# A change to a kernel

A Trainium2 kernel in Tile for eight cores. Each change is traced through the code before it is run; then its result is given, and at the end why.

## The inputs

From the reference program:

~~~python
kernel_name = 'mk_conv_preact_d1_conv_nhwc1024_a5e183'
_drawn_inputs = setup_float32
def setup_float32(seed: int = 0):
    np.random.seed(seed)
    _w = jnp.asarray
    def _rec_inputs():
        import jax
        import jax.numpy as jnp
        _gk = jax.random.key(0)
        x = -0.0002928 + 1 * jax.random.normal(jax.random.fold_in(_gk, 1), (2, 16, 128, 1024), jnp.float32)
        return x
    x = _rec_inputs()
    def _L0_conv_setup():
        import jax, jax.numpy as jnp
        import numpy as np
        EMBED_DIM = 1024
        NUM_HEADS = 16
        LB_HEADS = 8
        LA_HEADS = 8
        HEAD_DIM = EMBED_DIM // NUM_HEADS
        def _masked_attention(xf, Wq, Wk, Wv, lookahead):
            q = jnp.einsum('bnd,hed->bhne', xf, Wq)
            k = jnp.einsum('bnd,hed->bhne', xf, Wk)
            v = jnp.einsum('bnd,hed->bhne', xf, Wv)
            scale = 1.0 / jnp.sqrt(jnp.asarray(q.shape[-1], q.dtype))
            s = jnp.einsum('bhqe,bhke->bhqk', q, k) * scale
            n = s.shape[-1]
            i = jnp.arange(n)
            mask = i[:, None] <= i[None, :] if lookahead else i[:, None] >= i[None, :]
            s = jnp.where(mask, s, jnp.finfo(s.dtype).min)
            p = jax.nn.softmax(s, axis=-1)
            return jnp.einsum('bhqk,bhke->bhqe', p, v)
        key = jax.random.key(0)
        ks = jax.random.split(key, 8)
        B, T, F, D = (2, 16, 128, EMBED_DIM)
        def xavier(k, shape):
            fan_out, fan_in = (shape[-2], shape[-1])
            lim = float(np.sqrt(6.0 / (fan_in + fan_out)))
            return jax.random.uniform(k, shape, jnp.float32, -lim, lim)
        return {'x': jax.random.normal(ks[0], (B, T, F, D), jnp.float32), 'Wq_lb': xavier(ks[1], (LB_HEADS, HEAD_DIM, D)), 'Wk_lb': xavier(ks[2], (LB_HEADS, HEAD_DIM, D)), 'Wv_lb': xavier(ks[3], (LB_HEADS, HEAD_DIM, D)), 'Wq_la': xavier(ks[4], (LA_HEADS, HEAD_DIM, D)), 'Wk_la': xavier(ks[5], (LA_HEADS, HEAD_DIM, D)), 'Wv_la': xavier(ks[6], (LA_HEADS, HEAD_DIM, D)), 'Wo': xavier(ks[7], (D, D))}
    _L0_conv_all = _L0_conv_setup()
    _L0_conv_in = {k: v for k, v in _L0_conv_all.items() if k in ('Wq_lb', 'Wk_lb', 'Wv_lb', 'Wq_la', 'Wk_la', 'Wv_la', 'Wo', )}
    del _L0_conv_all
    return {
        "x": x,
        "L0_conv_Wq_lb": _L0_conv_in["Wq_lb"],
        "L0_conv_Wk_lb": _L0_conv_in["Wk_lb"],
        "L0_conv_Wv_lb": _L0_conv_in["Wv_lb"],
        "L0_conv_Wq_la": _L0_conv_in["Wq_la"],
        "L0_conv_Wk_la": _L0_conv_in["Wk_la"],
        "L0_conv_Wv_la": _L0_conv_in["Wv_la"],
        "L0_conv_Wo": _L0_conv_in["Wo"],
    }
def setup_float32(seed=0):
    import zlib
    import numpy as np
    out = dict(_drawn_inputs(seed))
    spreads = {}
    factors = {}
    for name, (base, spread) in spreads.items():
        noise = np.random.default_rng([zlib.crc32(name.encode()), seed]).standard_normal(out[name].shape)
        drawn = base * np.exp(spread * noise) if base else spread * noise
        out[name] = jnp.asarray(drawn.astype(out[name].dtype))
    for name, factor in factors.items():
        out[name] = (out[name] * factor).astype(out[name].dtype)
    return out
def setup_inputs():
    return {k: jnp.asarray(v).astype(jnp.bfloat16) for k, v in setup_float32(0).items()}
~~~

## The kernel

This version passes the check below.

~~~python
from collections import deque
from concourse import bass, mybir
from concourse.masks import make_identity
BF = mybir.dt.bfloat16
F32 = mybir.dt.float32
ACT = mybir.ActivationFunctionType
OP = mybir.AluOpType
ENG = mybir.EngineType
GROUPS = [list(range(8))]
SIDES = ("lb", "la")
NS = 896
def input_shard_spec():
    spec = {"x": ("core_a", None, None, None)}
    for w in ("Wq", "Wk", "Wv"):
        for side in SIDES:
            spec[f"L0_conv_{w}_{side}"] = (("core_b", "hbm"), None, None)
    return spec
class Filler:
    def __init__(self):
        self.items = deque()
        self.cost = 0.0
    def add(self, name, gen, cost, front=False):
        item = [name, gen, cost]
        (self.items.appendleft if front else self.items.append)(item)
        self.cost += cost
    def _step(self):
        item = self.items[0]
        try:
            c = next(item[1])
            item[2] -= c
            self.cost -= c
            return c
        except StopIteration:
            self.cost -= item[2]
            self.items.popleft()
            return 0.0
    def pull(self, budget):
        while budget > 0 and self.items:
            budget -= self._step()
    def require(self, name):
        while any(i[0] == name for i in self.items):
            self._step()
def kernel(tc, ins, outs):
    nc = tc.nc
    x = ins["x"]
    out = outs[0]
    xf = x[0].rearrange("t p d -> (t p) d")
    with (
        tc.sbuf_pool(name="const", bufs=1) as const,
        tc.sbuf_pool(name="big", bufs=1) as big,
        tc.sbuf_pool(name="work", bufs=1) as work,
        tc.psum_pool(name="ps", bufs=1) as ps,
    ):
        def w2(name):
            return ins[f"L0_conv_{name}"].rearrange("h e d -> (h e) d")
        wT = {}
        def load_w(w, t):
            wT[w, t] = big.tile([128, 8, 128], BF, name=f"{w}{t}")
            nc.sync.dma_start_transpose(out=wT[w, t][:], in_=w2(f"{w}_{SIDES[t]}"))
        xT = [big.tile([128, 2048], BF, name=f"xT{c}") for c in range(8)]
        def load_x(c):
            nc.sync.dma_start_transpose(out=xT[c][:], in_=xf[:, 128 * c : 128 * c + 128])
        load_x(0)
        load_x(1)
        load_w("Wk", 0)
        load_w("Wq", 0)
        for c in range(2, 8):
            load_x(c)
        for w, t in (("Wv", 0), ("Wk", 1), ("Wq", 1), ("Wv", 1)):
            load_w(w, t)
        woT = big.tile([128, 8, 1024], BF, name="woT")
        nc.sync.dma_start_transpose(out=woT[:], in_=ins["L0_conv_Wo"][:, :])
        xres = big.tile([128, 2, 4, 512], BF, name="xres")
        pid = nc.sync.partition_id()
        for t in range(2):
            for hh in range(2):
                src = x[0, bass.ds((pid % 4) * 2 + (8 * t + hh), 1), :, :]
                for n in range(2):
                    p0 = 64 * n + 32 * hh
                    nc.sync.dma_start(
                        out=xres[p0 : p0 + 32, t, :, :],
                        in_=src[:, :, 512 * n : 512 * n + 512].rearrange("o (g j) f -> j (o g) f", g=4),
                    )
        ident = const.tile([128, 128], BF, name="ident")
        make_identity(nc, ident[:])
        gA_ = const.tile([128, 128], F32, name="gA_")
        gB_ = const.tile([128, 128], F32, name="gB_")
        for m, v in ((gA_, NS / 2048.0 / 32.0), (gB_, 1.0 / (2048.0 * 32.0))):
            nc.vector.memset(m[:], 0.0)
            for g in range(4):
                nc.vector.memset(m[32 * g : 32 * g + 32, 32 * g : 32 * g + 32], v)
        epsv = const.tile([128, 2], F32, name="epsv")
        nc.vector.memset(epsv[:], 0.0)
        nc.vector.memset(epsv[:, 1:2], 1e-5)
        mhalf = const.tile([128, 1], F32, name="mhalf")
        nc.vector.memset(mhalf[:], -0.5)
        vv = [[big.tile([128, 2, 65], BF, name=f"v{t}_{i}") for i in range(16)] for t in range(2)]
        for t in range(2):
            for i in range(16):
                nc.gpsimd.memset(vv[t][i][:, :, 64:65], 1.0)
        kT = [big.tile([128, 2048], BF, name=f"kT{t}") for t in range(2)]
        qT = [big.tile([128, 2048], BF, name=f"qT{t}") for t in range(2)]
        sA = [ps.tile([128, 2, 512], F32, name="s", bufs=2) for _ in range(2)]
        oA = [ps.tile([128, 512], F32, name="o", bufs=2) for _ in range(2)]
        gA = ps.tile([128, 512], F32, name="g", bufs=2)
        stat = ps.tile([128, 8, 2], F32, name="g", bufs=2)
        accs = [sA[0][:, 0, :], sA[0][:, 1, :], sA[1][:, 0, :], sA[1][:, 1, :], oA[0][:], oA[1][:], gA[:]]
        jobs = [("Wk", 0), ("Wq", 0), ("Wk", 1), ("Wq", 1), ("Wk", 2), ("Wq", 2), ("Wk", 3)]
        junk = work.tile([128, 2048 - NS], BF, name="junk")
        gs = [work.tile([128, 3], F32, name=f"gs{c}") for c in range(8)]
        def normalise(c):
            nc.vector.tensor_scalar(
                out=xT[c][:], in0=xT[c][:], scalar1=gs[c][:, 0:1], scalar2=gs[c][:, 2:3],
                op0=OP.subtract, op1=OP.mult,
            )
        def kq(c):
            for (w, n), acc in zip(jobs, accs):
                nc.tensor.matmul(
                    acc, wT[w, 0][:, c, :], xT[c][:, 512 * n : 512 * n + 512], start=c == 0, stop=c == 7
                )
        with tc.manual_schedule(engines={ENG.PE, ENG.DVE, ENG.Activation}):
            for c in range(8):
                st = work.tile([128, 2, 6], F32, name="st", bufs=3)
                mv = work.tile([128, 2], F32, name="mv", bufs=3)
                sm = work.tile([128, 2], F32, name="sm", bufs=3)
                nc.scalar.activation(junk[:], xT[c][:, NS:], ACT.Square, accum_out=sm[:, 1:2])
                nc.scalar.activation(junk[:], xT[c][:, NS:], ACT.Identity, accum_out=sm[:, 0:1])
                for i in range(2):
                    nc.vector.bn_stats(out=st[:, i, :], in_=xT[c][:, NS // 2 * i : NS // 2 * (i + 1)])
                nc.vector.bn_aggr(out=mv[:], in_=st[:])
                nc.vector.scalar_tensor_tensor(
                    out=mv[:, 1:2], in0=mv[:, 0:1], scalar=mv[:, 0:1], in1=mv[:, 1:2], op0=OP.mult, op1=OP.add
                )
                nc.tensor.matmul(stat[:, c, :], gA_[:], mv[:], start=True, stop=False)
                nc.tensor.matmul(stat[:, c, :], gB_[:], sm[:], start=False, stop=True)
                if c:
                    normalise(c - 1)
                    kq(c - 1)
                nc.vector.tensor_tensor(out=gs[c][:, 0:2], in0=stat[:, c, :], in1=epsv[:], op=OP.add)
                nc.vector.scalar_tensor_tensor(
                    out=gs[c][:, 1:2], in0=gs[c][:, 0:1], scalar=gs[c][:, 0:1], in1=gs[c][:, 1:2],
                    op0=OP.mult, op1=OP.subtract, reverse1=True,
                )
                nc.gpsimd.tensor_tensor(out=gs[c][:, 2:3], in0=gs[c][:, 1:2], in1=mhalf[:], op=OP.pow)
            normalise(7)
            kq(7)
            for i, ((w, n), acc) in enumerate(zip(jobs, accs)):
                dst = (kT if w == "Wk" else qT)[0][:, 512 * n : 512 * n + 512]
                if i % 2 == 0:
                    nc.scalar.copy(dst, acc)
                else:
                    nc.vector.tensor_copy(dst, acc)
        MM = 0.265
        def project(w, t, n):
            acc = ps.tile([128, 512], F32, name="g", bufs=2)
            for c in range(8):
                nc.tensor.matmul(
                    acc[:], wT[w, t][:, c, :], xT[c][:, 512 * n : 512 * n + 512], start=c == 0, stop=c == 7
                )
                if c == 7:
                    nc.vector.tensor_copy((kT if w == "Wk" else qT)[t][:, 512 * n : 512 * n + 512], acc[:])
                yield MM
        def project_v(t, n):
            for i in range(4 * n, 4 * n + 4):
                acc = ps.tile([128, 512], F32, name="g", bufs=2)
                for c in range(8):
                    nc.tensor.matmul(
                        acc[:, 0:128], xT[c][:, 128 * i : 128 * i + 128], wT["Wv", t][:, c, :],
                        start=c == 0, stop=c == 7,
                    )
                    if c == 7:
                        nc.vector.tensor_copy(
                            vv[t][i][:, :, 0:64], acc[:, 0:128].rearrange("p (h e) -> p h e", h=2)
                        )
                    yield MM / 4
        oT = {}
        recv = {}
        send = {}
        def output(cc, sem, t, qc):
            acc = ps.tile([128, 512], F32, name="g", bufs=2)
            for k in range(8):
                for n in range(2):
                    nc.tensor.matmul(
                        acc[64 * n : 64 * n + 64, :], oT[t, qc][:, k, :, :].rearrange("p h j -> p (h j)"),
                        woT[:, k, 512 * n : 512 * n + 512], start=k == 0, stop=k == 7, skip_group_check=True,
                    )
                if k == 7:
                    nc.vector.tensor_tensor(
                        out=send[t, qc][:], in0=acc[:], in1=xres[:, t, qc, :], op=OP.add,
                    )
                    gather(cc, sem, t, qc)
                yield MM
        def gather(cc, sem, t, qc):
            r = recv[t, qc]
            n = cc.remote_dma_broadcast_einops(r[:], send[t, qc][:], remote_sem=sem, repeat="R p f -> S p R f")
            cc.wait_inc(sem, n, acquire=[r[:]])
            for b in range(2):
                o5 = out[b, 8 * t : 8 * t + 8, 32 * qc : 32 * qc + 32, :].rearrange(
                    "(c h) j (n f) -> n h j c f", h=2, n=2
                )
                for n in range(2):
                    for hh in range(2):
                        p0 = 64 * n + 32 * hh
                        nc.sync.dma_start(out=o5[n, hh], in_=r[p0 : p0 + 32, 4 * b : 4 * b + 4, :])
        rec = big.tile([128, 8, 2, 4], F32, name="rec")
        def tiles_of(t, qc):
            rng = {}
            for i in range(4):
                rng[i] = (128 * i, 512) if t == 0 else (0, 128 * i + 128)
            order = (0, 1, 3, 2) if t == 0 else (3, 2, 0, 1)
            a, b, c, d = order
            full = range(0, 4 * qc) if t == 0 else range(4 * qc + 4, 16)
            tiles = [[(kt, 0, 512, 0)] for kt in full]
            tiles.append([(4 * qc + a, *rng[a], 0)])
            wb = rng[b][1] - rng[b][0]
            tiles.append([(4 * qc + b, *rng[b], 0), (4 * qc + c, *rng[c], wb)])
            tiles.append([(4 * qc + d, *rng[d], 0)])
            return tiles
        def scores(t, qc, tile_):
            s = ps.tile([128, 2, 512], F32, name="s", bufs=2)
            width = 0
            for kt, lo, hi, col in tile_:
                for h in range(2):
                    nc.tensor.matmul(
                        s[:, h, col : col + hi - lo],
                        kT[t][64 * h : 64 * h + 64, 128 * kt : 128 * kt + 128],
                        qT[t][64 * h : 64 * h + 64, 512 * qc + lo : 512 * qc + hi],
                        start=True, stop=True,
                    )
                width = col + hi - lo
            return s, width
        def softmax_part(t, qc, tile_, s, width):
            res = []
            segs = []
            for kt, lo, hi, col in tile_:
                p = work.tile([128, 2, 512], BF, name="p", bufs=8)
                nc.scalar.activation(p[:, :, lo:hi], s[:, :, col : col + hi - lo], ACT.Exp, scale=0.125)
                i = kt - 4 * qc
                if 0 <= i < 4:
                    d = 128 * i
                    sgn = 1 if t == 0 else -1
                    nc.gpsimd.affine_select(
                        out=p[:, :, d : d + 128], in_=p[:, :, d : d + 128], pattern=[[0, 2], [sgn, 128]],
                        compare_op=OP.is_ge, fill=0.0, base=0, channel_multiplier=-sgn,
                    )
                    z = d - 128 if (t == 0 and i % 2 == 1) else d + 128 if (t == 1 and i % 2 == 0) else None
                    if z is not None:
                        nc.gpsimd.memset(p[:, :, z : z + 128], 0.0)
                res.append((kt, lo, hi, p))
            return res
        def weighted(t, qc, parts, o, state):
            for kt, lo, hi, p in parts:
                state["left"] -= 1
                for h in range(2):
                    for m in range(2):
                        if 256 * m >= hi or 256 * m + 256 <= lo:
                            continue
                        for par in range(2):
                            g = 2 * m + par
                            nc.tensor.matmul(
                                o[h][:, 65 * g : 65 * g + 65], p[:, h, 256 * m + par : 256 * m + 256 : 2],
                                vv[t][kt][:, h, :], start=state["first"][h], stop=state["left"] == 0,
                                skip_group_check=True,
                            )
                            state["first"][h] = False
        def finish(t, qc, o):
            ons = []
            for h in range(2):
                ov = o[h][:, 0:260].rearrange("p (g e) -> p g e", g=4)
                r = rec[:, t * 4 + qc, h, :]
                nc.vector.reciprocal(r, ov[:, :, 64])
                on = work.tile([128, 4, 64], BF, name="on", bufs=4)
                nc.vector.tensor_tensor(
                    out=on[:], in0=ov[:, :, 0:64], in1=r.unsqueeze(2).broadcast_to([128, 4, 64]), op=OP.mult
                )
                ons.append(on)
            def flip():
                tp = ps.tile([128, 2, 2, 128], BF, name="g", bufs=2)
                for h in range(2):
                    for m in range(2):
                        nc.tensor.transpose(
                            tp[:, h, m, :], ons[h][:, 2 * m : 2 * m + 2, :].rearrange("p g e -> p (g e)"), ident[:]
                        )
                oT[t, qc] = work.tile([128, 8, 2, 32], BF, name="oT", bufs=8)
                for h in range(2):
                    nc.vector.tensor_copy(
                        oT[t, qc][:, :, h, :].rearrange("p k j -> p j k"),
                        tp[:, h].rearrange("p m (j k) -> p (m j) k", k=8),
                    )
            return flip
        chunks = [(0, 0), (0, 1), (0, 2), (0, 3), (1, 3), (1, 2), (1, 1), (1, 0)]
        for t, qc in chunks:
            send[t, qc] = big.tile([128, 512], BF, name=f"send{t}{qc}")
            recv[t, qc] = big.tile([128, 8, 512], BF, name=f"recv{t}{qc}")
        with (
            tc.collective(replica_groups=GROUPS, shared_outs=[r[:] for r in recv.values()], sems=8) as cc,
            tc.manual_schedule(engines={ENG.PE}),
        ):
            fill = Filler()
            for n in range(4):
                fill.add(f"V0{n}", project_v(0, n), 8 * MM)
                if n == 1:
                    fill.add("Wq03", project("Wq", 0, 3), 8 * MM)
            for n in (3, 2, 1, 0):
                fill.add(f"Wk1{n}", project("Wk", 1, n), 8 * MM)
                fill.add(f"Wq1{n}", project("Wq", 1, n), 8 * MM)
                fill.add(f"V1{n}", project_v(1, n), 8 * MM)
            batches = []
            for ci, (t, qc) in enumerate(chunks):
                tl = tiles_of(t, qc)
                if t == 1:
                    tl = tl[-3:] + tl[:-3]
                for b0 in range(0, len(tl), 2):
                    batches.append((ci, t, qc, tl[b0 : b0 + 2], b0 + 2 >= len(tl)))
            future_wo = 8 * 8 * MM
            pend = None
            flips = []
            oacc = {}
            def drain_batch(pb):
                nonlocal future_wo
                ci, t, qc, parts, last = pb
                fill.require(f"V{t}{qc}")
                if ci not in oacc:
                    oacc[ci] = (
                        [ps.tile([128, 512], F32, name="o", bufs=2) for _ in range(2)],
                        {"first": [True, True], "left": (4 * qc + 4) if t == 0 else (16 - 4 * qc)},
                    )
                o, state = oacc[ci]
                for pr in parts:
                    weighted(t, qc, pr, o, state)
                if last:
                    flips.append((t, qc, finish(t, qc, o), ci))
            for bi, (ci, t, qc, tl, last) in enumerate(batches):
                if t == 0 and qc == 3:
                    fill.require("Wq03")
                if t == 1:
                    fill.require(f"Wk1{qc}")
                    fill.require(f"Wq1{qc}")
                ss = [scores(t, qc, tl_) for tl_ in tl]
                parts = [softmax_part(t, qc, tl_, *s) for tl_, s in zip(tl, ss)]
                ready, flips[:] = flips[:], []
                for ft, fq, flip, fci in ready:
                    flip()
                    fill.add(f"O{ft}{fq}", output(cc, cc.sems[fci], ft, fq), 8 * MM, front=bi > len(batches) - 4)
                    future_wo -= 8 * MM
                if pend is not None:
                    drain_batch(pend)
                left = len(batches) - bi
                fill.pull((fill.cost + future_wo - 8 * MM) / left)
                pend = (ci, t, qc, parts, last)
            drain_batch(pend)
            fill.pull(1e9)
            for ft, fq, flip, fci in flips:
                flip()
                fill.add(f"O{ft}{fq}", output(cc, cc.sems[fci], ft, fq), 8 * MM)
            fill.pull(1e9)
~~~

## The check

Each version is built for the chip and then run in the instruction-level simulator with its race detector on. The run must end, and the outputs must be finite and agree with the reference within bounds. A version can fail by a data race, a semaphore race, a deadlock, NaN or inf, wrong values, a read of memory that it has not written, or a refusal by the build. The simulator fills memory that was never written with NaN and refuses most reads of bytes that still belong to an earlier tile. Tile gives a tile its slot at its first write; tiles of one tag take their slots in the order in which the code first writes them, while other ready work may be reordered; a deadlock over slots is found when the kernel is built.

## Change 1, to the kernel above

~~~diff
--- before.py
+++ after.py
@@ -1,4 +1,5 @@
 from collections import deque
+from contextlib import ExitStack
 from concourse import bass, mybir
 from concourse.masks import make_identity
 BF = mybir.dt.bfloat16
@@ -8,7 +9,7 @@
 ENG = mybir.EngineType
 GROUPS = [list(range(8))]
 SIDES = ("lb", "la")
-NS = 896
+NP = 512
 def input_shard_spec():
     spec = {"x": ("core_a", None, None, None)}
     for w in ("Wq", "Wk", "Wv"):
@@ -20,11 +21,16 @@
         self.items = deque()
         self.cost = 0.0
     def add(self, name, gen, cost, front=False):
-        item = [name, gen, cost]
-        (self.items.appendleft if front else self.items.append)(item)
+        item = [name, gen, cost, False]
+        if front:
+            begun = bool(self.items) and self.items[0][3]
+            self.items.insert(1 if begun else 0, item)
+        else:
+            self.items.append(item)
         self.cost += cost
     def _step(self):
         item = self.items[0]
+        item[3] = True
         try:
             c = next(item[1])
             item[2] -= c
@@ -83,12 +89,10 @@
                     )
         ident = const.tile([128, 128], BF, name="ident")
         make_identity(nc, ident[:])
-        gA_ = const.tile([128, 128], F32, name="gA_")
         gB_ = const.tile([128, 128], F32, name="gB_")
-        for m, v in ((gA_, NS / 2048.0 / 32.0), (gB_, 1.0 / (2048.0 * 32.0))):
-            nc.vector.memset(m[:], 0.0)
-            for g in range(4):
-                nc.vector.memset(m[32 * g : 32 * g + 32, 32 * g : 32 * g + 32], v)
+        nc.vector.memset(gB_[:], 0.0)
+        for g in range(4):
+            nc.vector.memset(gB_[32 * g : 32 * g + 32, 32 * g : 32 * g + 32], 1.0 / (2048.0 * 32.0))
         epsv = const.tile([128, 2], F32, name="epsv")
         nc.vector.memset(epsv[:], 0.0)
         nc.vector.memset(epsv[:, 1:2], 1e-5)
@@ -106,35 +110,35 @@
         stat = ps.tile([128, 8, 2], F32, name="g", bufs=2)
         accs = [sA[0][:, 0, :], sA[0][:, 1, :], sA[1][:, 0, :], sA[1][:, 1, :], oA[0][:], oA[1][:], gA[:]]
         jobs = [("Wk", 0), ("Wq", 0), ("Wk", 1), ("Wq", 1), ("Wk", 2), ("Wq", 2), ("Wk", 3)]
-        junk = work.tile([128, 2048 - NS], BF, name="junk")
+        junk = work.tile([128, 2048], BF, name="junk")
+        junk2 = work.tile([128, 2048], BF, name="junk2")
         gs = [work.tile([128, 3], F32, name=f"gs{c}") for c in range(8)]
         def normalise(c):
-            nc.vector.tensor_scalar(
-                out=xT[c][:], in0=xT[c][:], scalar1=gs[c][:, 0:1], scalar2=gs[c][:, 2:3],
-                op0=OP.subtract, op1=OP.mult,
-            )
+            pieces = [(nc.vector, 0, 2048 - NP), (nc.gpsimd, 2048 - NP, 2048)]
+            if c == 7:
+                pieces = [(nc.vector, 0, 512), (nc.vector, 512, 1024), (nc.vector, 1024, 2048)]
+            for eng, lo, hi in pieces:
+                eng.tensor_scalar(
+                    out=xT[c][:, lo:hi], in0=xT[c][:, lo:hi], scalar1=gs[c][:, 0:1], scalar2=gs[c][:, 2:3],
+                    op0=OP.subtract, op1=OP.mult,
+                )
         def kq(c):
             for (w, n), acc in zip(jobs, accs):
                 nc.tensor.matmul(
                     acc, wT[w, 0][:, c, :], xT[c][:, 512 * n : 512 * n + 512], start=c == 0, stop=c == 7
                 )
-        with tc.manual_schedule(engines={ENG.PE, ENG.DVE, ENG.Activation}):
+        with tc.manual_schedule(engines={ENG.PE, ENG.DVE, ENG.Activation, ENG.Pool}):
             for c in range(8):
-                st = work.tile([128, 2, 6], F32, name="st", bufs=3)
-                mv = work.tile([128, 2], F32, name="mv", bufs=3)
                 sm = work.tile([128, 2], F32, name="sm", bufs=3)
-                nc.scalar.activation(junk[:], xT[c][:, NS:], ACT.Square, accum_out=sm[:, 1:2])
-                nc.scalar.activation(junk[:], xT[c][:, NS:], ACT.Identity, accum_out=sm[:, 0:1])
-                for i in range(2):
-                    nc.vector.bn_stats(out=st[:, i, :], in_=xT[c][:, NS // 2 * i : NS // 2 * (i + 1)])
-                nc.vector.bn_aggr(out=mv[:], in_=st[:])
-                nc.vector.scalar_tensor_tensor(
-                    out=mv[:, 1:2], in0=mv[:, 0:1], scalar=mv[:, 0:1], in1=mv[:, 1:2], op0=OP.mult, op1=OP.add
-                )
-                nc.tensor.matmul(stat[:, c, :], gA_[:], mv[:], start=True, stop=False)
-                nc.tensor.matmul(stat[:, c, :], gB_[:], sm[:], start=False, stop=True)
+                nc.scalar.activation(junk[:], xT[c][:], ACT.Square, accum_out=sm[:, 1:2])
+                nc.vector.tensor_scalar(
+                    out=junk2[:], in0=xT[c][:], scalar1=1.0, scalar2=0.0, op0=OP.mult, op1=OP.add,
+                    accum_out=sm[:, 0:1],
+                )
                 if c:
                     normalise(c - 1)
+                nc.tensor.matmul(stat[:, c, :], gB_[:], sm[:], start=True, stop=True)
+                if c:
                     kq(c - 1)
                 nc.vector.tensor_tensor(out=gs[c][:, 0:2], in0=stat[:, c, :], in1=epsv[:], op=OP.add)
                 nc.vector.scalar_tensor_tensor(
@@ -188,12 +192,16 @@
                     nc.vector.tensor_tensor(
                         out=send[t, qc][:], in0=acc[:], in1=xres[:, t, qc, :], op=OP.add,
                     )
-                    gather(cc, sem, t, qc)
+                    r = recv[t, qc]
+                    n_ = cc.remote_dma_broadcast_einops(
+                        r[:], send[t, qc][:], remote_sem=sem, repeat="R p f -> S p R f"
+                    )
+                    sent.append([0, sem, n_, t, qc])
                 yield MM
-        def gather(cc, sem, t, qc):
+        sent = []
+        def gather(cc, sem, n_, t, qc):
             r = recv[t, qc]
-            n = cc.remote_dma_broadcast_einops(r[:], send[t, qc][:], remote_sem=sem, repeat="R p f -> S p R f")
-            cc.wait_inc(sem, n, acquire=[r[:]])
+            cc.wait_inc(sem, n_, acquire=[r[:]])
             for b in range(2):
                 o5 = out[b, 8 * t : 8 * t + 8, 32 * qc : 32 * qc + 32, :].rearrange(
                     "(c h) j (n f) -> n h j c f", h=2, n=2
@@ -292,10 +300,9 @@
         for t, qc in chunks:
             send[t, qc] = big.tile([128, 512], BF, name=f"send{t}{qc}")
             recv[t, qc] = big.tile([128, 8, 512], BF, name=f"recv{t}{qc}")
-        with (
-            tc.collective(replica_groups=GROUPS, shared_outs=[r[:] for r in recv.values()], sems=8) as cc,
-            tc.manual_schedule(engines={ENG.PE}),
-        ):
+        with ExitStack() as stack:
+            stack.enter_context(tc.manual_schedule(engines={ENG.PE, ENG.Pool}))
+            cc = None
             fill = Filler()
             for n in range(4):
                 fill.add(f"V0{n}", project_v(0, n), 8 * MM)
@@ -317,7 +324,6 @@
             flips = []
             oacc = {}
             def drain_batch(pb):
-                nonlocal future_wo
                 ci, t, qc, parts, last = pb
                 fill.require(f"V{t}{qc}")
                 if ci not in oacc:
@@ -330,7 +336,23 @@
                     weighted(t, qc, pr, o, state)
                 if last:
                     flips.append((t, qc, finish(t, qc, o), ci))
+            def receive(age):
+                for e in sent:
+                    e[0] += 1
+                while sent and sent[0][0] > age:
+                    gather(cc, *sent.pop(0)[1:])
+            def outputs():
+                nonlocal future_wo
+                for ft, fq, fci in waiting:
+                    fill.add(f"O{ft}{fq}", output(cc, cc.sems[fci], ft, fq), 8 * MM, front=True)
+                    future_wo -= 8 * MM
+                waiting.clear()
+            waiting = []
             for bi, (ci, t, qc, tl, last) in enumerate(batches):
+                if ci == 2 and cc is None:
+                    cc = stack.enter_context(
+                        tc.collective(replica_groups=GROUPS, shared_outs=[r[:] for r in recv.values()], sems=8)
+                    )
                 if t == 0 and qc == 3:
                     fill.require("Wq03")
                 if t == 1:
@@ -341,8 +363,10 @@
                 ready, flips[:] = flips[:], []
                 for ft, fq, flip, fci in ready:
                     flip()
-                    fill.add(f"O{ft}{fq}", output(cc, cc.sems[fci], ft, fq), 8 * MM, front=bi > len(batches) - 4)
-                    future_wo -= 8 * MM
+                    waiting.append((ft, fq, fci))
+                if cc is not None:
+                    outputs()
+                    receive(1)
                 if pend is not None:
                     drain_batch(pend)
                 left = len(batches) - bi
@@ -352,5 +376,7 @@
             fill.pull(1e9)
             for ft, fq, flip, fci in flips:
                 flip()
-                fill.add(f"O{ft}{fq}", output(cc, cc.sems[fci], ft, fq), 8 * MM)
+                waiting.append((ft, fq, fci))
+            outputs()
             fill.pull(1e9)
+            receive(-1)
~~~

### Trace

1. The hunks in order.
   - `ExitStack` is imported; `NS` gives way to `NP = 512`.
   - `Filler.add` gains a begun flag and inserts behind a begun head.
   - `gA_` is dropped; `gB_` alone is filled.
   - `junk` grows to 2048 columns and `junk2` is new; tags `st` and `mv` go.
   - `normalise` is cut into DVE and Pool pieces over `xT[c]`.
   - Pool joins the first manual schedule.
   - The sums come from ACT and DVE `accum_out`, and one matmul writes `stat`.
   - The broadcast stays in `output`; `gather` keeps the wait and output DMAs, through the list `sent`.
   - The collective is entered at `ci == 2`, inside a manual schedule of PE and Pool.
   - `receive`, `outputs` and `waiting` are added.

2. Statistics. Does one product still give both moments? ACT writes `sm[:, 1:2]`, the sum of squares over all 2048 columns. DVE writes `sm[:, 0:1]`, and its accumulated value is the plain sum. `gB_` holds 1/65536 in each 32×32 diagonal block; 32 partitions × 2048 columns = 65536. Thus `stat[:, c, 0]` is the mean and `stat[:, c, 1]` is E[x²]. After `epsv`, the reversed subtract gives E[x²]+eps−mean², as the old combination did. Both `sm` columns are written before the matmul reads them. The accumulators are fp32; the bf16 `junk` values are never read.

3. PSUM bits. Each `stat[:, c, :]` now has a single `start=True, stop=True` matmul. The Trainium skill's PSUM page says such a matmul clears bits over the whole bank but leaves data alone. No group in that bank stays open, and `gA` is in the other `g` slot, so the accumulation of `kq` is untouched. DVE reads of the bank against the next PE write lie within one tile, which Tile orders.

4. Normalisation, by trips.
   - c=0: sums, matmul, `gs[0]`, pow on Pool; no normalise.
   - c=1: DVE sums `xT[1]`, then normalises `xT[0]` columns 0 to 1536 while Pool does 1536 to 2048; then `stat`, then `kq(0)`.
   - c=4: the same with chunks 4 and 3.
   - After the loop: `normalise(7)` covers 0–512, 512–1024, 1024–2048 on DVE.

   Every column is covered once. Could normalisation overwrite `xT[c]` before ACT or DVE has summed it? Those reads of chunk c are emitted one trip earlier on the same tile, so Tile supplies the waits. Pool order is pow(c−1), piece(c−1), pow(c), and each needs only earlier work: no cycle. The Pool `tensor_scalar` uses SBUF operands and two fp32 scalars on all 128 partitions; nothing touches PSUM.

5. Space per partition. `wT` 12288, `xT` 32768, `woT` 16384, `xres` 8192, `vv` 8320, `kT` and `qT` 16384, `rec` 256, `send` 8192, `recv` 65536, constants about 780, `p` 16384, `on` 2048, `oT` 8192, the two junks 8192, `sm` and `gs` about 120. The sum is about 204,040 bytes. The SBUF page puts the usable size near 208 KiB, 212,992 bytes. About 8.9 KB is spare, and rounding each 260-byte `vv` tile to 288 costs under 1 KB.

6. Filler with tag `g`, two slots. Can front insertion leave two open accumulators, with `flip` needing a third slot? Only `items[0]` is ever stepped, so only it can be begun. A new item goes to index 1 in that case, so the begun generator finishes first. At a flip at most one accumulator is open; `tp` takes the other slot and is released by its two copies. Each chunk has at least three tiles, hence two batches, and at most one flip is ready per trip. With `front=True` for every `O` item, the old `appendleft` could open a second accumulator; this one cannot.

7. Deferred outputs. For chunks 0 and 1 the flips place entries in `waiting` while `cc` is None, and no `O` item is queued. At the first batch with `ci == 2` the collective is entered before `outputs()`. With several waiting, repeated front insertion reverses their order, but each carries its own `fci`, semaphore and buffers. `oT` has 8 slots for 8 chunks, so late consumption blocks no later flip. `waiting` and `sent` exist before their first call, and `nonlocal future_wo` is now in the function that assigns it.

8. Receives. An entry is `[0, sem, n_, t, qc]`; `sent.pop(0)[1:]` matches `gather`'s parameters. It ages 1 on the next trip, 2 on the one after, and is then waited for, since 2 > 1. At the end `receive(-1)` empties the list after `fill.pull(1e9)`. Eight sends use eight semaphores, each waited on once with its own count, so no different increment can meet a wait. The output DMAs read `r` after `acquire=[r[:]]`.

9. Does Pool in program order close a cycle? Affine selects for batch b are emitted before that trip's broadcasts, and each broadcast needs `send`, made from older PE and DVE work. A wait follows that core's own broadcast of the same chunk, and all cores emit the same sequence. If the wait sits on Pool, the peers' matching broadcasts still precede their own waits. A batch makes at most three `p` tiles; with the pending batch that is six of eight slots. The dependencies point backwards.

10. Late entry of the collective. Could a peer write `recv` before this core is ready? `recv` has no other local writer, and it is declared in `shared_outs` at entry, before any broadcast. The stack closes the collective first, then the schedule, after `receive(-1)`. How entry behaves inside a manual schedule that includes Pool is not in the printed lines; no shown line makes it fault.

11. The weighing. Arithmetic, slots, space and semaphores close. The riskiest new access is the delayed read of `recv` after a collective entered midway; `cc.wait_inc(sem, n_, acquire=[r[:]])` with one semaphore per chunk closes it. What remains is builder behaviour at that entry. The forecast is a pass.

Verdict before the run: it passes the check (chance of passing: 77 in 100).

### Result

The version passed the check.

## Why change 1 passed

A near version deadlocked:

~~~text
concourse.bass_interp.DeadlockException: Deadlock detected!
Tile g_746 (needed by I-747, InstMatmult from kernel.py::284) is waiting for a slot of tag 'g' (without tag= or offset=, a tile's tag is its name) of pool 'ps' (bufs=2); all of that tag's slots are held by g_699, g_725.
If the tiles on a line above must be live at the same time, raise bufs= for their tag or give some of them another tag.
Core 0, ins I-748, InstMatmult from kernel.py::284 deadlocked waiting for instruction I-747, InstMatmult from kernel.py::284 to start in instruction I-748
[cut]
~~~

From that version to this one:

~~~diff
--- before.py
+++ after.py
@@ -22,9 +22,14 @@
         self.cost = 0.0
     def add(self, name, gen, cost, front=False):
-        item = [name, gen, cost]
-        (self.items.appendleft if front else self.items.append)(item)
+        item = [name, gen, cost, False]
+        if front:
+            begun = bool(self.items) and self.items[0][3]
+            self.items.insert(1 if begun else 0, item)
+        else:
+            self.items.append(item)
         self.cost += cost
     def _step(self):
         item = self.items[0]
+        item[3] = True
         try:
             c = next(item[1])
~~~

The easiest place to break was tag `g`, with `bufs=2`. It serves `project`, `project_v`, `output` and the `tp` tile of `flip`. A generator suspended at `yield` with its accumulation unfinished holds one slot until its last matmul and the DVE instruction that reads the accumulator, a copy in the projections and an add in `output`.

In the near version `add` used `appendleft` for every front item. An `O` item could go ahead of a begun projection, be begun itself, and leave two accumulators open when the next `flip` asked for `tp`.

The message fits: `g_746`, needed by `I-747`, waits while `g_699` and `g_725` hold both slots. Counting lines puts that frame at `nc.tensor.transpose` in `flip`. The code leaves only suspended generators as holders, since every finished accumulator and earlier `tp` is released by instructions already emitted. With `appendleft` the one that went ahead is an `O` item; the message does not name the item it overtook. PE is manually scheduled, so the matmuls that would free them come after `I-747`, and `I-748` waits behind it.

Here `item[3] = True` marks a begun item and `self.items.insert(1 if begun else 0, item)` puts the new one behind it. Only `items[0]` is stepped, so at most one `g` accumulator is open at a flip, and `tp` has the second slot. The rule comes from the code and the message: two slots, so at most one suspended holder.

On a chip. No chip run of this version is shown, and a pass in the simulator leaves that open.

The trace in hindsight. The forecast was right, and step 6 decided it with the real cause. Step 7 is false in "For chunks 0 and 1 the flips place entries in `waiting` while `cc` is None". Chunk 0 has batches 0 and 1, chunk 1 has 2 to 5; their flips run at trips 3 and 7, and `cc` is entered at trip 6. Only chunk 0 waits so, and its claim "With several waiting" does not arise. Step 1's "The broadcast stays in `output`" is inexact: the call stood in `gather`, which `output` called, and the diff moves it. Step 11 put the greatest risk at the read of `recv`, while the near version broke at tag `g`. Step 9's "six of eight slots" is five: a batch with three `p` tiles adjoins batches with at most two. Step 9 guessed where the wait sits; `cc.wait_inc` by default executes nothing. Step 10 rested on unprinted entry behaviour; the pass settles that doubt for the simulator only.

To carry over. When work is queued ahead of generators that suspend with a PSUM accumulator open, count the begun generators that can hold slots of the tag at the moment another user of that tag needs one.
